# A change to a kernel

A Trainium2 kernel in raw Bass. Each change is traced through the code before it is run; then its result is given, and at the end why.

## The inputs

The reference program's inputs, by name, type and shape:

~~~text
x: float32 [6250, 128]
src: int32 [106250]
dst: int32 [106250]
edge_attr_16: float32 [106250, 16]
edge_attr_3: float32 [106250, 3]
edge_weight: float32 [106250]
edge_weight1: float32 [106250, 1]
L0_gnn_Wq: float32 [128, 128]
L0_gnn_bq: float32 [128]
L0_gnn_Wk: float32 [128, 128]
L0_gnn_bk: float32 [128]
L0_gnn_Wv: float32 [128, 128]
L0_gnn_bv: float32 [128]
L0_gnn_We1: float32 [128, 1]
L0_gnn_be1: float32 [128]
L0_gnn_We2: float32 [8, 128]
L0_gnn_be2: float32 [8]
L0_gnn_Wo: float32 [128, 128]
L0_gnn_bo: float32 [128]
L0_gnn_ln_g: float32 [128]
L0_gnn_ln_b: float32 [128]
L1_gnn_W_l: float32 [128, 128]
L1_gnn_b_l: float32 [128]
L1_gnn_W_r: float32 [128, 128]
L1_gnn_b_r: float32 [128]
L1_gnn_att: float32 [4, 32]
L1_gnn_bias: float32 [128]
L2_gnn_W: float32 [128, 128]
L2_gnn_att_src: float32 [128]
L2_gnn_att_dst: float32 [128]
L2_gnn_bias: float32 [128]
L2_gnn_gamma: float32 [128]
L2_gnn_beta: float32 [128]
L3_gnn_Wr0: float32 [128, 128]
L3_gnn_br0: float32 [128]
L3_gnn_Ws0: float32 [128, 128]
L3_gnn_Wr1: float32 [128, 128]
L3_gnn_br1: float32 [128]
L3_gnn_Ws1: float32 [128, 128]
~~~

## The kernel

This version passes the check below. Parts that the changes do not touch are left out, as marked.

~~~python
from contextlib import ExitStack, contextmanager
import concourse.bass as bass
from concourse import mybir
P = 128
N = 6250
E = 106250
D = 128
NB = 50
NP = NB * P
G = 7
R = 126
W = G * P
T = R * G
EP = T * P
SLOTS = 3
# ... lines 16 to 19 left out
HB = 50
# ... lines 21 to 30 left out
class Stage:
    def __init__(self, nc, name, stack):
        self.nc, self.name, self.stack, self.sems = nc, name, stack, []
    def sem(self, name):
        s = self.nc.alloc_semaphore(f"{self.name}_{name}")
        self.sems.append(s)
        return s
    def sb(self, name, shape, dt=F32):
        return self.stack.enter_context(self.nc.sbuf_tensor(f"{self.name}_{name}", shape, dt))
    def ps(self, name, shape, dt=F32):
        return self.stack.enter_context(self.nc.psum_tensor(f"{self.name}_ps_{name}", shape, dt))
# ... lines 42 to 44 left out
        st = Stage(nc, name, stack)
# ... lines 46 to 48 left out
class Chain:
    def __init__(self, eng, sem):
        self.eng, self.sem, self.n = eng, sem, 0
    def __call__(self, ins):
        self.n += 1
        ins.then_inc(self.sem, 1)
        self.eng.wait_ge(self.sem, self.n)
def pipelined(eng, rounds, slots, prepare, finish):
    def steps(i, more):
# ... lines 58 to 64 left out
    with eng.Fori(0, rounds - 1) as i:
        steps(i, True)
    steps(rounds - 1, False)
def over_tiles(ap, inner):
    g = ap.shape[1]
    return ap.rearrange("p (g o) -> p g o", o=1).to_broadcast([ap.shape[0], g, inner])
def per_tile(ap, g=G):
    return ap.rearrange("p (o n) -> p o n", o=1).to_broadcast([ap.shape[0], g, ap.shape[1]])
def group(col, gi, width=1):
    return col[:, bass.ds(gi * (G * width), G * width)]
class Order:
    def __init__(self, nc, name, keep):
# ... lines 77 to 82 stand in the diff
        self.rel_bf = sb("rel_bf", [P, T], BF16)
        self.base = sb("base", [1, R * 8], I32)
        self.weight = sb("weight", [P, T])
        self.start = sb("start", [R, W])
        self.end = sb("end", [R, W])
        self.has_start = sb("has_start", [1, R])
        self.has_end = sb("has_end", [1, R])
def constants(nc, keep, orders):
    class C:
        pass
    c = C()
    sb = lambda n, s, dt=F32: keep.enter_context(nc.sbuf_tensor(f"const_{n}", s, dt))
    c.ident, c.ident_bf = sb("ident", [P, P]), sb("ident_bf", [P, P], BF16)
# ... lines 96 to 104 stand in the diff
                pool.memset(c.ident[:], 0.0).then_inc(ident_ready, 1)
                pool.wait_ge(ident_ready, 1)
                pool.affine_select(out=c.ident[:], in_=c.ident[:], compare_op=ALU.not_equal, fill=1.0, base=0,
                                   pattern=[[-1, P]], channel_multiplier=1).then_inc(ident_ready, 1)
                pool.iota(c.lane[:], [[0, 1]], base=0, channel_multiplier=1,
                          allow_small_or_imprecise_dtypes=True).then_inc(made, 1)
                pool.iota(c.column[:], [[1, P]], base=0, channel_multiplier=0,
                          allow_small_or_imprecise_dtypes=True).then_inc(made, 1)
                pool.memset(c.ones[:], 1.0).then_inc(ones_ready, 1)
                pool.wait_ge(ones_ready, 1)
                pool.affine_select(out=c.before[:], in_=c.ones[:], compare_op=ALU.is_ge, fill=0.0, base=-1,
# ... lines 116 to 132 stand in the diff
        key, other = st.sb("key", [P, T], I32), st.sb("other", [P, T], I32)
        weight, real = st.sb("weight", [P, T]), st.sb("real", [P, T])
        bits = st.sb("bits", [P, T], I32)
        lo_bf, hi, hi_bf = (st.sb(n, [P, T], BF16) for n in ("lo_bf", "hi", "hi_bf"))
# ... lines 137 to 143 left out
        ps_counts, ps_sums = st.ps("counts", [P, 512]), st.ps("sums", [P, 512])
        loaded, steps, paid, split = (st.sem(n) for n in ("loaded", "steps", "paid", "split"))
        cleared, hot_ready, hot_used, counted, copied, summed = (
            st.sem(n) for n in ("cleared", "hot_ready", "hot_used", "counted", "copied", "summed"))
        with nc.Block() as block:
# ... lines 149 to 164 left out
            def _(dve):
                link = Chain(dve, steps)
# ... lines 167 to 172 left out
                link(dve.tensor_scalar(hi_bf[:], hi[:], float(P), None, ALU.mult))
# ... lines 174 to 179 left out
                if not counted_before:
                    dve.sem_inc(hot_used, 2)
                    with dve.Fori(0, R // 2) as i:
                        for s in range(2):
                            gi = 2 * i + s
                            dve.wait_ge(hot_used, gi + 1)
                            dve.tensor_tensor(one_lo[:, s], per_tile(c.column[:]), over_tiles(group(lo_bf, gi), P),
                                              ALU.is_equal).then_inc(hot_ready, 1)
                            dve.tensor_tensor(one_hi[:, s], per_tile(c.column[:, 0:HB]), over_tiles(group(hi, gi), HB),
                                              ALU.is_equal).then_inc(hot_ready, 1)
                    dve.wait_ge(hot_ready, 2 * R)
                dve.wait_ge(summed, 1)
                link(dve.tensor_copy(totals[:], ps_sums[:, 64:64 + HB]))
                link(dve.tensor_tensor_scan(upto[:], c.ones[:, 0:HB], totals[:], 0.0, ALU.mult, ALU.add))
# ... lines 194 to 196 left out
            def _(pe):
                pe.wait_ge(cleared, 1)
                pe.matmul(ps_counts[:, 0:HB], zero[:], zero[:, 0:HB], start=True, stop=True, skip_group_check=True)
                if not counted_before:
                    with pe.Fori(0, R // 2) as i:
                        for s in range(2):
                            gi = 2 * i + s
                            pe.wait_ge(hot_ready, 2 * gi + 2)
                            for j in range(G):
                                mm = pe.matmul(ps_counts[:, 0:HB], one_lo[:, s, j, :], one_hi[:, s, j, :],
                                               start=False, stop=True, skip_group_check=True)
                            mm.then_inc(hot_used, 1)
# ... lines 209 to 211 left out
                pe.matmul(ps_sums[:, 64:64 + HB], c.ones[:], counts[:], start=True, stop=True).then_inc(summed, 1)
# ... lines 213 to 218 left out
        ps_lo, ps_key = st.ps("lo", [P, 8, P]), st.ps("key", [P, 8, P])
        ps_run, ps_look = st.ps("run", [P, 512]), st.ps("look", [P, G, 64])
        (spread, keys_read, lo_t_ready, ran, snapped, looked, picked_s, look_read, ranked, placed, staged, slot_free,
         pool_go, at_ready) = (
            st.sem(n) for n in ("spread", "keys_read", "lo_t", "ran", "snapped", "looked", "picked", "look_read",
                                "ranked", "placed", "staged", "slot_free", "pool_go", "at_ready"))
        hot2_ready = st.sem("hot2_ready")
        scattered = [st.sem(f"scattered{s}") for s in range(2)]
        if count_next is not None:
            next_one_lo, next_one_hi = st.sb("next_one_lo", [P, 2, G, P], BF16), st.sb("next_one_hi", [P, 2, G, HB], BF16)
            next_ready, next_copied = st.sem("next_ready"), st.sem("next_copied")
        with nc.Block() as block:
            @block.tensor
            def _(pe):
                def spread_keys(i, s):
                    gi = 2 * i + s
                    pe.wait_ge(keys_read, gi + 1)
                    for j in range(G):
# ... lines 237 to 241 left out
                        mm = pe.matmul(ps_key[:, j, :], b, c.ident_bf[:], start=False, stop=True)
                    mm.then_inc(spread, 1)
# ... lines 244 to 262 left out
                pe.matmul(ps_run[:, 0:HB], c.ident[:], first[:], start=True, stop=True,
# ... lines 264 to 278 left out
            def _(dve):
                def compare(i, s):
                    gi = 2 * i + s
                    dve.tensor_tensor(one_lo[:, s], per_tile(c.column[:]), over_tiles(group(lo_bf, gi), P),
                                      ALU.is_equal).then_inc(hot2_ready, 1)
                    dve.tensor_tensor(one_hi[:, s], per_tile(c.column[:, 0:HB]), over_tiles(group(hi, gi), HB),
                                      ALU.is_equal).then_inc(hot2_ready, 1)
                    if count_next is not None:
                        dve.tensor_tensor(next_one_lo[:, s], per_tile(c.column[:]), over_tiles(group(next_lo, gi), P),
                                          ALU.is_equal).then_inc(next_ready, 1)
                        dve.tensor_tensor(next_one_hi[:, s], per_tile(c.column[:, 0:HB]),
                                          over_tiles(group(next_hi, gi), HB), ALU.is_equal).then_inc(next_ready, 1)
# ... lines 291 to 293 left out
                    for j in range(G):
                        dve.scalar_tensor_tensor(same[:, j, :], ps_key[:, j, :], pay[:, bass.ds(gi * G + j, 1), 0],
                                                 c.before[:], ALU.is_equal, ALU.mult,
# ... lines 297 to 299 left out
                def place(i, s):
                    gi = 2 * i + s
                    dve.wait_ge(looked, gi * G + G)
                    dve.tensor_tensor(picked[:], one_hi[:, s], ps_look[:, :, 0:HB], ALU.mult).then_inc(look_read, 1)
# ... lines 304 to 316 left out
            def _(pool):
                with pool.Fori(0, R // 2) as i:
                    for s in range(2):
# ... lines 320 to 323 left out
                        for j in range(G):
                            pool.indirect_dma_start(
                                o.payload, bass.IndirectOffsetOnAxis(ap=at_i[:, s, j:j + 1].bitcast(U32), axis=0),
# ... lines 327 to 332 left out
                        sp.wait_ge(scattered[s], 16 * G * (i + 1))
                        sp.sem_inc(slot_free, 1)
    with stage(nc, f"rows_{o.name}") as st:
        rows = st.sb("rows", [R, W, 4])
        key, rel = st.sb("key", [R, W]), st.sb("rel", [R, W])
# ... lines 338 to 343 stand in the diff
        with nc.Block() as block:
            @block.sync
            def _(sp):
                sp.dma_start(rows[:].rearrange("r w f -> r (w f)"),
                             o.payload.rearrange("(r w) f -> r (w f)", w=W)).then_inc(loaded, 16)
                sp.wait_ge(steps, 2)
                with nc.allow_non_contiguous_dma(reason="one key per row"):
                    sp.dma_start(last_key[1:R, :], edge_keys[0:R - 1, W - 1, 0:1]).then_inc(loaded, 16)
                    sp.dma_start(next_key[0:R - 1, :], edge_keys[1:R, 0, 0:1]).then_inc(loaded, 16)
                sp.wait_ge(based, 1)
                sp.dma_start(o.base_dram.rearrange("o (r g) -> (o r) g", g=8), base_i[:]).then_inc(based2, 16)
# ... lines 355 to 366 stand in the diff
                link(dve.tensor_copy(base_i[:, 0:G], firsts))
# ... lines 368 to 373 stand in the diff
                link(dve.tensor_tensor(o.end[:, W - 1:W], key[:, W - 1:W], next_key[0:R, :], ALU.not_equal))
                link(dve.tensor_reduce(flag[:, 0:1], o.start[:], AX.X, ALU.max))
                link(dve.tensor_reduce(flag[:, 1:2], o.end[:], AX.X, ALU.max))
                dve.wait_ge(turned, 1)
                link(dve.tensor_copy(o.has_start[:], ps_flag[0:1, 0, 0:R]))
# ... lines 379 to 385 stand in the diff
            (rows[:, :, 1], [o.other[:, 0:T]]), (rel[:], [o.rel[:], o.rel_bf[:]]), (rows[:, :, 2], [o.weight[:]])])
        if o.real is not None:
            with stage(nc, f"real_{o.name}") as st2:
                done = st2.sem("done")
# ... lines 390 to 395 left out
def rows_to_columns(nc, c, name, pairs):
    with stage(nc, name) as st:
        ps = st.ps("turn", [P, 2, 8, P])
        turned, copied = st.sem("turned"), st.sem("copied")
        with nc.Block() as block:
            @block.tensor
            def _(pe):
                done = 0
                for n, (row, cols) in enumerate(pairs):
                    if n >= 2:
                        pe.wait_ge(copied, sum(len(x) for _, x in pairs[:n - 1]))
                    for g in range(G):
                        mm = pe.transpose(ps[:, n % 2, g, 0:R], row[:, g * P:(g + 1) * P], c.ident[0:R, 0:R])
                    mm.then_inc(turned, 1)
            @block.scalar
            def _(act):
                for n, (row, cols) in enumerate(pairs):
                    act.wait_ge(turned, n + 1)
                    for col in cols:
                        act.copy(col.rearrange("p (r g) -> p g r", g=G),
                                 ps[:, n % 2, 0:G, 0:R]).then_inc(copied, 1)
                act.wait_ge(copied, sum(len(x) for _, x in pairs))
def load_weights(nc, name, loads):
    with stage(nc, name) as st:
        loaded = st.sem("loaded")
# ... lines 421 to 429 left out
def transpose_weights(nc, c, name, pairs):
    with stage(nc, name) as st:
        ps = st.ps("turn", [P, len(pairs), 512])
        turned, copied = st.sem("turned"), st.sem("copied")
        with nc.Block() as block:
            @block.tensor
            def _(pe):
                for n, (dst, src) in enumerate(pairs):
                    k, m = src.shape
                    pe.transpose(ps[0:m, n, 0:k], src, c.ident[0:k, 0:k]).then_inc(turned, 1)
            @block.vector
            def _(dve):
                for n, (dst, src) in enumerate(pairs):
                    k, m = src.shape
                    dve.wait_ge(turned, n + 1)
                    dve.tensor_copy(dst, ps[0:m, n, 0:k]).then_inc(copied, 1)
                dve.wait_ge(copied, len(pairs))
def node_tables(nc, c, name, x, weight, bias, out_w, tables, dots=None):
    with stage(nc, name) as st:
        xs, xt, y = st.sb("xs", [P, 2, CB, D]), st.sb("xt", [P, 2, CB, D]), st.sb("y", [P, 2, CB, out_w])
        prod, dot = st.sb("prod", [P, CB, D]), st.sb("dot", [P, 2, CB])
        ps_t, ps_y = st.ps("t", [P, 8, P]), st.ps("y", [P, CB, 512])
        xs_ready, turned, xt_ready, multiplied, y_ready, dot_ready, slot_free = (
            st.sem(n) for n in ("xs_ready", "turned", "xt_ready", "multiplied", "y_ready", "dot_ready", "slot_free"))
        stored = [st.sem(f"stored{s}") for s in range(2)]
        n_st = len(tables) + (dots is not None)
        with nc.Block() as block:
            @block.scalar
            def _(act):
                with act.Fori(0, NC // 2) as i:
                    for s in range(2):
                        n = 2 * i + s
                        act.wait_ge(multiplied, n + 1)
                        act.copy(xs[:, s], x[:, bass.ds(n * CB, CB), :]).then_inc(xs_ready, 1)
# ... lines 464 to 466 left out
            def _(pe):
                pe.sem_inc(multiplied, 2)
                with pe.Fori(0, NC // 2) as i:
                    for s in range(2):
                        n = 2 * i + s
                        pe.wait_ge(xs_ready, n + 1)
                        for q in range(CB):
                            mm = pe.transpose(ps_t[:, q, :], xs[:, s, q, :], c.ident[:])
                        mm.then_inc(turned, 1)
                        pe.wait_ge(xt_ready, n + 1)
                        pe.wait_ge(y_ready, n + 1)
                        for q in range(CB):
                            mm = pe.matmul(ps_y[:, q, 0:out_w], xt[:, s, q, :], weight, start=True, stop=True)
                        mm.then_inc(multiplied, 1)
            @block.vector
            def _(dve):
                dve.sem_inc(y_ready, 1)
                with dve.Fori(0, NC // 2) as i:
                    for s in range(2):
# ... lines 486 to 490 left out
                        else:
                            dve.tensor_tensor(y[:, s], ps_y[:, :, 0:out_w], per_tile(bias, CB), ALU.add).then_inc(y_ready, 1)
                        if dots is not None:
                            dve.wait_ge(y_ready, n + 2)
                            dve.tensor_tensor(prod[:], y[:, s, :, 0:D], per_tile(dots[0], CB),
                                              ALU.mult).then_inc(dot_ready, 1)
# ... lines 497 to 517 left out
def edge_scores(nc, c, o, name, table, table_w, window, window_w, spill, spill_at, scores, heads, mode, k):
    with stage(nc, name) as st:
        idx = st.sb("idx", [P, SLOTS, G], I32)
        rel = st.sb("rel", [P, SLOTS, G], BF16)
# ... lines 522 to 526 left out
        ps_rel, ps_x = st.ps("rel", [P, 8, P]), st.ps("x", [P, 8, P])
        (idx_staged, rel_staged, spread, hot_ready, expanded, consumed, reduced, scored, spill_done, pool_go, multiplied,
         leaked) = (
            st.sem(n) for n in ("idx_staged", "rel_staged", "spread", "hot_ready", "expanded", "consumed", "reduced",
                                "scored", "spill_done", "pool_go", "multiplied", "leaked"))
        gathered, win_loaded, spilled = ([st.sem(f"{n}{s}") for s in range(SLOTS)]
                                         for n in ("gathered", "win_loaded", "spilled"))
        bias_mode = mode == "dot"
        if bias_mode:
            length = st.sb("length", [P, SLOTS, G])
            hidden, warm = st.sb("hidden", [P, G, P]), st.sb("warm", [P, 1])
            warmed = st.sem("warmed")
            ps_len, ps_bias = st.ps("len", [P, 8, P]), st.ps("bias", [P, G, H0])
            len_staged, len_spread, hid_ready, biased = (
                st.sem(n) for n in ("len_staged", "len_spread", "hid_ready", "biased"))
        with nc.Block() as block:
            @block.scalar
            def _(act):
                def columns_and_windows(i, s):
                    gi = SLOTS * i + s
                    act.wait_ge(consumed, gi + 1)
                    act.copy(rel[:, s], group(o.rel_bf, gi)).then_inc(rel_staged, 1)
                    if bias_mode:
                        act.copy(length[:, s], group(o.weight, gi)).then_inc(len_staged, 1)
                    _, base = nc.values_load_multi_w_load_instructions(
                        o.base[0:1, bass.ds(gi * 8, 8)], engines=[act.engine], min_val=0, max_val=N,
                        skip_runtime_bounds_check_because="keys are node numbers")
                    with nc.allow_non_contiguous_dma(reason="a row of one value per node"):
                        for j in range(G):
                            act.dma_start(win[:, s, j, :], window[bass.ds(base[j], P), :]).then_inc(win_loaded[s], 16)
# ... lines 557 to 597 left out
            def _(pe):
                def spread_columns(i, s):
                    gi = SLOTS * i + s
                    pe.wait_ge(rel_staged, gi + 1)
                    pe.wait_ge(hot_ready, gi + 1)
                    for j in range(G):
                        mm = pe.matmul(ps_rel[:, j, :], rel[:, s, j:j + 1].to_broadcast([P, P]), c.ident_bf[:],
                                       start=True, stop=True)
                    mm.then_inc(spread, 1)
                    if bias_mode:
                        pe.wait_ge(len_staged, gi + 1)
                        pe.wait_ge(hid_ready, gi + 1)
                        for j in range(G):
                            mm = pe.matmul(ps_len[:, j, :], length[:, s, j:j + 1].to_broadcast([P, P]), c.ident[:],
                                           start=True, stop=True)
                        mm.then_inc(len_spread, 1)
                def expand_windows(i, s):
                    gi = SLOTS * i + s
                    pe.wait_ge(hot_ready, gi + 2)
                    pe.wait_ge(win_loaded[s], (16 * G) * (i + 1))
                    pe.wait_ge(consumed, gi + SLOTS)
                    for j in range(G):
                        mm = pe.matmul(ps_x[:, j, 0:window_w], hot_t[:, s, j, :], win[:, s, j, :], start=True, stop=True)
                    mm.then_inc(expanded, 1)
                    if bias_mode:
                        pe.wait_ge(hid_ready, gi + 2)
                        pe.wait_ge(scored, gi + 1)
                        for j in range(G):
                            mm = pe.matmul(ps_bias[:, j, :], hidden[:, j, :], k["we2t"], start=True, stop=True)
                        mm.then_inc(biased, 1)
# ... lines 628 to 631 left out
            def _(dve):
                def one_hot(i, s):
                    gi = SLOTS * i + s
                    dve.wait_ge(spread, gi + 1)
                    dve.tensor_scalar(hot_t[:, s], ps_rel[:, 0:G, :], c.lane[:, 0:1], None,
                                      ALU.is_equal).then_inc(hot_ready, 1)
                def score(i, s):
# ... lines 639 to 643 left out
                    out = scores[:, bass.ds(gi * (G * heads), G * heads)]
                    if mode == "dot":
                        dve.tensor_tensor(prod[:], ps_x[:, 0:G, :], rows[:, s, :, 0:D], ALU.mult).then_inc(consumed, 1)
# ... lines 647 to 651 left out
                        dve.scalar_tensor_tensor(out, red[:], 1.0 / (D // heads) ** 0.5,
                                                 ps_bias[:].rearrange("p g h -> p (g h)"),
                                                 ALU.mult, ALU.add).then_inc(scored, 1)
                    elif mode == "gat2":
                        dve.tensor_tensor(prod[:], ps_x[:, 0:G, :], rows[:, s], ALU.add).then_inc(consumed, 1)
                        dve.wait_ge(consumed, gi + (SLOTS + 1))
                        dve.scalar_tensor_tensor(act_m[:], prod[:], 0.2, prod[:], ALU.mult, ALU.max).then_inc(leaked, 1)
                        dve.wait_ge(leaked, gi + 1)
                        dve.tensor_tensor(prod[:], act_m[:], per_tile(k["att"]), ALU.mult).then_inc(multiplied, 1)
# ... lines 661 to 663 left out
                    else:
                        dve.tensor_tensor(prod[:], rows[:, s], per_tile(k["att"]), ALU.mult).then_inc(multiplied, 1)
# ... lines 666 to 670 left out
                        dve.scalar_tensor_tensor(out, act_m[:, 0, 0:G], 0.2, act_m[:, 0, 0:G],
                                                 ALU.mult, ALU.max).then_inc(scored, 1)
# ... lines 673 to 675 left out
                dve.sem_inc(hot_ready, 1)
# ... lines 677 to 679 left out
def weighted_sum(nc, c, o, name, acc, alpha, heads, spill=None, table=None):
    with stage(nc, name) as st:
        rows = st.sb("rows", [P, SLOTS, G, D])
        hot, msg = st.sb("hot", [P, SLOTS, G, P]), st.sb("msg", [P, SLOTS, G, D])
        idx = st.sb("idx", [P, SLOTS, G], I32)
        ps_sum = st.ps("sum", [P, SLOTS, 8, P])
        per_slot = lambda n: [st.sem(f"{n}{s}") for s in range(SLOTS)]
        loaded, ready, hot_ready, summed = (per_slot(n) for n in ("loaded", "ready", "hot_ready", "summed"))
        pool_go, joined = st.sem("pool_go"), st.sem("joined")
        parts = [acc, st.sb("odd", [P, NP])]
# ... lines 690 to 697 stand in the diff
            w = alpha[:, bass.ds((SLOTS * i + s) * (G * heads), G * heads)]
            eng.tensor_tensor(msg[:, s].rearrange("p g (h d) -> p (g h) d", h=heads),
                              rows[:, s].rearrange("p g (h d) -> p (g h) d", h=heads),
                              over_tiles(w, D // heads), ALU.mult).then_inc(ready[s], 1)
        with nc.Block() as block:
            if spill is not None:
                @block.sync
# ... lines 705 to 710 stand in the diff
                @block.gpsimd
                def _(pool):
                    for s in range(SLOTS):
                        pool.sem_inc(ready[s], 1)
                    with pool.Fori(0, R // SLOTS) as i:
                        for s in range(SLOTS):
                            pool.wait_ge(summed[s], i + 1)
# ... lines 718 to 720 left out
                    for s in range(SLOTS):
                        pool.wait_ge(ready[s], R // SLOTS + 1)
                @block.scalar
                def _(act):
# ... lines 725 to 737 stand in the diff
                    with act.Fori(0, R // SLOTS) as i:
                        for s in range(SLOTS):
                            act.wait_ge(ready[s], i + 1)
                            act.copy(idx[:, s], group(o.other, SLOTS * i + s)).then_inc(idx_staged[s], 1)
                @block.gpsimd
                def _(pool):
                    with pool.Fori(0, R // SLOTS) as i:
                        for s in range(SLOTS):
                            pool.wait_ge(idx_staged[s], i + 1)
                            pool.sem_inc(pool_go, 1)
                            for j in range(G):
                                pool.indirect_dma_start(
                                    rows[:, s, j, :], None, table,
                                    bass.IndirectOffsetOnAxis(ap=idx[:, s, j:j + 1].bitcast(U32), axis=0)
                                ).then_inc(loaded[s], 16)
            @block.vector
            def _(dve):
                def gathered_messages(i, s):
                    dve.tensor_tensor(hot[:, s], per_tile(c.column[:]), over_tiles(group(o.rel, SLOTS * i + s), P),
                                      ALU.is_equal).then_inc(hot_ready[s], 1)
                    dve.wait_ge(loaded[s], (16 * G) * (i + 1))
                    messages(dve, i, s)
                def add(i, s):
                    _, base = nc.values_load_multi_w_load_instructions(
                        o.base[0:1, bass.ds((SLOTS * i + s) * 8, 8)], engines=[dve.engine], min_val=0, max_val=N,
                        skip_runtime_bounds_check_because="keys are node numbers")
                    dve.wait_ge(summed[s], i + 2)
                    for j in range(G):
                        at = parts[j % 2][:, bass.ds(base[j], P)]
# ... lines 767 to 783 left out
                for last in last_of:
                    dve.wait_ge(added[SLOTS - 1][last], R // SLOTS + 1)
                dve.tensor_tensor(acc[:], acc[:], parts[1][:], ALU.add).then_inc(joined, 1)
                dve.wait_ge(joined, 1)
            @block.tensor
# ... lines 789 to 801 stand in the diff
                    for last in last_of:
                        pe.wait_ge(added[s][last], i + 1)
                    for j in range(G):
                        mm = pe.matmul(ps_sum[:, s, j, :], msg[:, s, j, :], hot[:, s, j, :], start=True, stop=True)
                    mm.then_inc(summed[s], 1)
                for s in range(SLOTS):
                    pe.sem_inc(summed[s], 1)
                if spill is None:
                    with pe.Fori(0, R // SLOTS) as i:
# ... lines 811 to 816 stand in the diff
    with stage(nc, name) as st:
        e, f, g = st.sb("e", [R, heads, W]), st.sb("f", [R, W]), st.sb("g", [R, W])
        keep, keep_end, neg = st.sb("keep", [R, W]), st.sb("keep_end", [R, W]), st.sb("neg", [R, W])
        r_keep, r_keep_end, r_neg = st.sb("r_keep", [1, R]), st.sb("r_keep_end", [1, R]), st.sb("r_neg", [1, R])
        last, carry = st.sb("last", [R, 1]), st.sb("carry", [R, 1])
        chain_row = st.sb("chain_row", [1, R + 1])
        col_max, max_row, neg_max = st.sb("col_max", [R, H0]), st.sb("max_row", [1, H0]), st.sb("neg_max", [R, H0])
        ps_row, ps_col, ps_turn = st.ps("row", [P, 512]), st.ps("col", [P, 512]), st.ps("turn", [P, 2, 8, P])
        (steps, turned, copied, last_ready, row_turned, row_ready, col_turned, exp_in, exp_out, max_in, max_t, max_row_s,
         max_all, done) = (
            st.sem(n) for n in ("steps", "turned", "copied", "last_ready", "row_turned", "row_ready", "col_turned",
# ... lines 828 to 830 left out
        with nc.Block() as block:
            @block.tensor
            def _(pe):
                for h in range(heads):
                    if h >= 2:
                        pe.wait_ge(copied, h - 1)
                    for t in range(G):
                        mm = pe.transpose(ps_turn[0:R, h % 2, t, :], cols[:, t, h, :], c.ident[:])
                    mm.then_inc(turned, 1)
                if first:
                    for h in range(heads):
                        pe.wait_ge(max_in, 1)
                        mm = pe.transpose(ps_col[0:1, 0:R] if h % 2 else ps_row[0:1, 0:R], col_max[:, h:h + 1],
                                          c.ident[0:R, 0:R])
                        mm.then_inc(max_t, 1)
                        pe.wait_ge(max_row_s, h + 1)
                    pe.matmul(ps_row[0:R, 0:heads], c.ones[0:1, 0:R], max_row[0:1, 0:heads],
                              start=True, stop=True).then_inc(max_all, 1)
                    pe.wait_ge(done, 1)
                for n in range(n_carry):
                    pe.wait_ge(last_ready, n + 1)
                    pe.transpose(ps_row[0:1, 0:R], last[:], c.ident[0:R, 0:R]).then_inc(row_turned, 1)
                    pe.wait_ge(row_ready, n + 1)
                    row = chain_row[0:1, 0:R] if n % 2 == 0 else chain_row[0:1, 1:R + 1]
                    pe.transpose(ps_col[0:R, 0:1], row, c.ident[0:1, 0:1]).then_inc(col_turned, 1)
            @block.scalar
            def _(act):
# ... lines 858 to 860 left out
                for h in range(heads):
                    act.wait_ge(exp_in, h + 1)
                    if first:
                        act.activation(e[:, h], e[:, h], ACT.Exp, bias=neg_max[:, h:h + 1]).then_inc(exp_out, 1)
# ... lines 865 to 868 left out
            def _(dve):
                link = Chain(dve, steps)
# ... lines 871 to 888 left out
                def whole(out, tmp):
                    link(dve.tensor_tensor(tmp, tmp, o.end[:], ALU.mult))
                    scanned(out, keep_end, tmp, 0.0, ALU.mult, ALU.add, r_keep_end[:], True)
                link(dve.tensor_scalar(keep[:], o.start[:], -1.0, 1.0, ALU.mult, ALU.add))
                link(dve.tensor_scalar(keep_end[:], o.end[:], -1.0, 1.0, ALU.mult, ALU.add))
                link(dve.tensor_scalar(neg[:], o.start[:], -BIG, None, ALU.mult))
                link(dve.tensor_scalar(r_keep[:], o.has_start[:], -1.0, 1.0, ALU.mult, ALU.add))
                link(dve.tensor_scalar(r_keep_end[:], o.has_end[:], -1.0, 1.0, ALU.mult, ALU.add))
                link(dve.tensor_scalar(r_neg[:], o.has_start[:], -BIG, None, ALU.mult))
                dve.wait_ge(copied, heads)
                if first:
                    link(dve.tensor_scalar(neg[:], first["real"], BIG, -BIG, ALU.mult, ALU.add))
                    for h in range(heads):
                        link(dve.scalar_tensor_tensor(e[:, h], e[:, h], first["be2"][0:R, h:h + 1], first["cut"],
                                                      ALU.add, ALU.mult))
# ... lines 904 to 911 left out
                    dve.tensor_scalar(neg_max[:], ps_row[0:R, 0:heads], -1.0, None, ALU.mult).then_inc(done, 1)
# ... lines 913 to 928 left out
        with stage(nc, name + "_turn") as st2:
            back, out = st2.sem("back"), st2.sem("out")
            with nc.Block() as block:
                @block.tensor
                def _(pe):
                    for h in range(heads):
                        if h >= 2:
                            pe.wait_ge(out, h - 1)
                        for t in range(G):
                            mm = pe.transpose(ps_turn[:, h % 2, t, 0:R], e[:, h, t * P:(t + 1) * P], c.ident[0:R, 0:R])
                        mm.then_inc(back, 1)
# ... lines 940 to 945 left out
def cutoff(nc, o, cut):
    with stage(nc, "cutoff") as st:
# ... lines 948 to 950 left out
        steps, turn_ready, sined = st.sem("steps"), st.sem("turn_ready"), st.sem("sined")
        two_pi = 6.283185307179586
        with nc.Block() as block:
# ... lines 954 to 969 left out
            def _(act):
                act.wait_ge(turn_ready, 1)
                act.activation(v[:], u[:], ACT.Sin, bias=half_pi[:, 0:1], scale=-two_pi).then_inc(sined, 1)
                act.wait_ge(sined, 1)
def batch_norm_relu(nc, acc, k):
    with stage(nc, "batch_norm") as st:
        sq = st.sb("sq", [P, N])
        m, scale, ss = st.sb("m", [P, 1]), st.sb("scale", [P, 1]), st.sb("ss", [P, 1])
        steps, centred, squared, scaled, out = (st.sem(n) for n in ("steps", "centred", "squared", "scaled", "out"))
        var_ready, rooted = st.sem("var_ready"), st.sem("rooted")
        a = acc[:, 0:N]
        with nc.Block() as block:
            @block.vector
            def _(dve):
                link = Chain(dve, steps)
                link(dve.tensor_scalar(a, a, k["bias"], None, ALU.add))
# ... lines 986 to 989 left out
                dve.wait_ge(squared, 1)
# ... lines 991 to 997 left out
            def _(act):
                act.wait_ge(centred, 1)
                act.activation(sq[:], a, ACT.Square, accum_out=ss[:, 0:1]).then_inc(squared, 1)
                act.wait_ge(squared, 1)
# ... lines 1002 to 1004 left out
                act.activation(a, a, ACT.Relu, bias=k["beta"], scale=scale[:, 0:1]).then_inc(out, 1)
                act.wait_ge(out, 1)
def node_update(nc, c, name, acc, x, mode, k):
    with stage(nc, name) as st:
# ... lines 1009 to 1012 left out
        var_ready, rs_ready, stats_go = st.sem("var_ready"), st.sem("rs_ready"), st.sem("stats_go")
        ps_y, ps_t = st.ps("y", [P, 2, 8, P]), st.ps("t", [P, 2, 8, P])
        at_ready, xs_ready, turned, xt_ready, multiplied, steps, slot_free, z_ready = (
            st.sem(n) for n in ("at_ready", "xs_ready", "turned", "xt_ready", "multiplied", "steps", "slot_free",
                                "z_ready"))
        z_free = st.sem("z_free")
        stored = [st.sem(f"stored{s}") for s in range(2)]
# ... lines 1020 to 1023 left out
        with nc.Block() as block:
            @block.scalar
            def _(act):
                def operands(i, s):
                    n = 2 * i + s
                    act.wait_ge(slot_free, n + 1)
                    act.copy(at[:, s].rearrange("p q d -> p (q d)"),
                             acc[:, bass.ds(n * (CB * P), CB * P)]).then_inc(at_ready, 1)
# ... lines 1032 to 1042 left out
            def _(pe):
                with pe.Fori(0, NC // 2) as i:
                    for s in range(2):
                        n = 2 * i + s
                        pe.wait_ge(at_ready, n + 1)
                        if own:
                            pe.wait_ge(xs_ready, n + 1)
                            for q in range(CB):
                                mm = pe.transpose(ps_t[:, s, q, :], xs[:, s, q, :], c.ident[:])
                            mm.then_inc(turned, 1)
                            pe.wait_ge(xt_ready, n + 1)
                        for q in range(CB):
                            out_q = ps_y[:, s, q, :]
                            if mode == "plain":
                                mm = pe.transpose(out_q, at[:, s, q, :], c.ident[:])
                            elif mode == "attend":
                                mm = pe.matmul(out_q, at[:, s, q, :], k["w"], start=True, stop=True)
                            else:
                                pe.matmul(out_q, at[:, s, q, :], k["wr"], start=True, stop=False)
                                mm = pe.matmul(out_q, xt[:, s, q, :], k["ws"], start=False, stop=True)
# ... lines 1063 to 1070 left out
                        def link(*several):
                            for ins in several:
                                count[0] += 1
                                ins.then_inc(steps, 1)
                            dve.wait_ge(steps, n * n_steps + count[0])
# ... lines 1076 to 1127 left out
def gnn_kernel(nc, out, x_in, src, dst, length, edge_weight, real, p):
    with ExitStack() as keep:
        sb = lambda n, s, dt=F32: keep.enter_context(nc.sbuf_tensor(n, s, dt))
# ... lines 1131 to 1176 left out
        column = lambda v: v.rearrange("(d o) -> d o", o=1)
# ... lines 1178 to 1265 left out
~~~

## The check

Each version is built for the chip and then run in the instruction-level simulator with its race detector on. The run must end, and the outputs must be finite and agree with the reference within bounds. A version can fail by a data race, a semaphore race, a deadlock, NaN or inf, wrong values, a read of memory that it has not written, or a refusal by the build. The simulator fills memory that was never written with NaN and refuses most reads of bytes that still belong to an earlier tile.

## Change 1, to the kernel above

~~~diff
--- before.py
+++ after.py
@@ -77,6 +77,7 @@
         self.name = name
         self.payload = nc.dram_tensor(f"payload_{name}", [EP, 4], F32).ap()
         self.base_dram = nc.dram_tensor(f"base_{name}", [1, R * 8], I32).ap()
+        self.rel_rows = nc.dram_tensor(f"rel_rows_{name}", [R, 8, P], BF16).ap()
         sb = lambda n, s, dt=F32: keep.enter_context(nc.sbuf_tensor(f"{name}_{n}", s, dt))
         self.other = sb("other", [P, T + SLOTS * G], I32)
         self.rel = sb("rel", [P, T])
@@ -96,9 +97,11 @@
     c.lane, c.column = sb("lane", [P, 1]), sb("column", [P, P])
     c.before, c.after = sb("before", [P, P]), sb("after", [P, P])
     c.ones = sb("ones", [P, P])
-    c.column_bf, c.minus_bf = sb("column_bf", [P, P], BF16), sb("minus_bf", [P, P], BF16)
+    c.minus_pick = sb("minus_pick", [8, G, P], BF16)
     with stage(nc, "constants") as st:
-        made, ones_ready, ident_ready, bf_ready = (st.sem(n) for n in ("made", "ones", "ident", "bf"))
+        pick = st.sb("pick", [8, G, P])
+        made, ones_ready, ident_ready, pick_ready, bf_ready = (
+            st.sem(n) for n in ("made", "ones", "ident", "pick_ready", "bf"))
         with nc.Block() as block:
             @block.gpsimd
             def _(pool):
@@ -116,17 +119,25 @@
                                    pattern=[[-1, P]], channel_multiplier=1).then_inc(made, 1)
                 pool.affine_select(out=c.after[:], in_=c.ones[:], compare_op=ALU.is_ge, fill=0.0, base=-1,
                                    pattern=[[1, P]], channel_multiplier=-1).then_inc(made, 1)
+                pool.iota(pick[:], [[0, G], [1, P]], base=0, channel_multiplier=0,
+                          allow_small_or_imprecise_dtypes=True).then_inc(pick_ready, 1)
+                pool.wait_ge(pick_ready, 1)
+                pool.affine_select(out=pick[:], in_=pick[:], compare_op=ALU.is_ge, fill=0.0, base=-7,
+                                   pattern=[[0, G], [0, P]], channel_multiplier=1).then_inc(pick_ready, 1)
+                pool.wait_ge(pick_ready, 2)
+                pool.affine_select(out=pick[:], in_=pick[:], compare_op=ALU.not_equal, fill=-1.0, base=0,
+                                   pattern=[[-1, G], [0, P]], channel_multiplier=1).then_inc(pick_ready, 1)
                 pool.wait_ge(made, 4)
             @block.vector
             def _(dve):
                 dve.wait_ge(ident_ready, 2)
                 dve.wait_ge(made, 4)
                 dve.tensor_copy(c.ident_bf[:], c.ident[:]).then_inc(bf_ready, 1)
-                dve.tensor_scalar(c.minus_bf[:], c.ident[:], -1.0, None, ALU.mult).then_inc(bf_ready, 1)
-                dve.tensor_copy(c.column_bf[:], c.column[:]).then_inc(bf_ready, 1)
+                dve.wait_ge(pick_ready, 3)
+                dve.tensor_copy(c.minus_pick[:], pick[:]).then_inc(bf_ready, 1)
                 for o in orders:
                     dve.memset(o.other[:, T:], 0).then_inc(bf_ready, 1)
-                dve.wait_ge(bf_ready, 3 + len(orders))
+                dve.wait_ge(bf_ready, 2 + len(orders))
     return c
 def sort_edges(nc, c, o, key_d, other_d, weight_d, real_d, counts, counted_before, count_next=None):
     with stage(nc, f"load_{o.name}") as st:
@@ -338,6 +349,7 @@
         last_key, next_key = st.sb("last_key", [P, 1]), st.sb("next_key", [P, 1])
         base_i = st.sb("base_i", [R, 8], I32)
         flag = st.sb("flag", [R, 2])
+        rel_ones = st.sb("rel_ones", [R, 8, P], BF16)
         loaded, steps, based, based2, turned = (st.sem(n) for n in ("loaded", "steps", "based", "based2", "turned"))
         edge_keys = o.payload.rearrange("(r w) f -> r w f", w=W)
         ps_flag = st.ps("flag", [P, 2, P])
@@ -355,12 +367,17 @@
                 sp.wait_ge(based2, 16)
                 sp.dma_start(o.base[:], o.base_dram).then_inc(based2, 16)
                 sp.wait_ge(based2, 32)
+                sp.wait_ge(steps, 8)
+                sp.dma_start(o.rel_rows.rearrange("r g e -> r (g e)"),
+                             rel_ones[:].rearrange("r g e -> r (g e)")).then_inc(based2, 16)
+                sp.wait_ge(based2, 48)
             @block.vector
             def _(dve):
                 link = Chain(dve, steps)
                 link(dve.memset(last_key[:], -1.0))
                 link(dve.memset(next_key[:], -1.0))
                 link(dve.memset(base_i[:], 0))
+                link(dve.memset(rel_ones[:], 1.0))
                 dve.wait_ge(loaded, 48)
                 link(dve.tensor_copy(key[:], rows[:, :, 0]))
                 firsts = key[:].rearrange("r (g e) -> r g e", e=P)[:, :, 0]
@@ -368,6 +385,7 @@
                 dve.sem_inc(based, 1)
                 link(dve.tensor_tensor(rel[:].rearrange("r (g e) -> r g e", e=P),
                                        key[:].rearrange("r (g e) -> r g e", e=P), over_tiles(firsts, P), ALU.subtract))
+                link(dve.tensor_copy(rel_ones[:, 0:G, :], rel[:].rearrange("r (g e) -> r g e", e=P)))
                 link(dve.tensor_tensor(o.start[:, 1:W], key[:, 1:W], key[:, 0:W - 1], ALU.not_equal))
                 link(dve.tensor_tensor(o.start[:, 0:1], key[:, 0:1], last_key[0:R, :], ALU.not_equal))
                 link(dve.tensor_tensor(o.end[:, 0:W - 1], key[:, 1:W], key[:, 0:W - 1], ALU.not_equal))
@@ -379,7 +397,7 @@
                 link(dve.tensor_copy(o.has_end[:], ps_flag[0:1, 1, 0:R]))
             @block.tensor
             def _(pe):
-                pe.wait_ge(steps, 12)
+                pe.wait_ge(steps, 14)
                 pe.transpose(ps_flag[0:1, 0, 0:R], flag[:, 0:1], c.ident[0:R, 0:R])
                 pe.transpose(ps_flag[0:1, 1, 0:R], flag[:, 1:2], c.ident[0:R, 0:R]).then_inc(turned, 1)
         rows_to_columns(nc, c, f"turn_{o.name}", [
@@ -690,8 +708,9 @@
         added = [[st.sem(f"added{s}_{j}") for j in range(G)] for s in range(SLOTS)]
         last_of = [(G - 1) // 2 * 2, (G - 2) // 2 * 2 + 1]
         if spill is not None:
-            square, ps_diff = st.sb("square", [P, G, P]), st.ps("diff", [P, 8, P])
-            differed, squared = st.sem("differed"), st.sem("squared")
+            ps_diff = st.ps("diff", [P, 8, P])
+            rel_rows = st.sb("rel_rows", [8, SLOTS, P], BF16)
+            differed, rel_loaded, squared = per_slot("differed"), per_slot("rel_loaded"), st.sem("squared")
         else:
             idx_staged = per_slot("idx_staged")
         def messages(eng, i, s):
@@ -705,6 +724,9 @@
                 def _(sp):
                     with sp.Fori(0, R // SLOTS) as i:
                         for s in range(SLOTS):
+                            sp.wait_ge(differed[s], i + 1)
+                            sp.dma_start(rel_rows[:, s, :], o.rel_rows[bass.ds(SLOTS * i + s, 1)]
+                                         .rearrange("r g e -> (r g) e")).then_inc(rel_loaded[s], 16)
                             sp.wait_ge(ready[s], i + 1)
                             sp.dma_start(rows[:, s].rearrange("p g d -> p (g d)"),
                                          spill[bass.ds((SLOTS * i + s) * P, P), :]).then_inc(loaded[s], 16)
@@ -725,13 +747,12 @@
                     with act.Fori(0, R // SLOTS) as i:
                         for s in range(SLOTS):
                             gi = SLOTS * i + s
-                            act.wait_ge(differed, gi + 1)
-                            act.activation(square[:], ps_diff[:, 0:G, :], ACT.Square).then_inc(squared, 1)
+                            act.wait_ge(differed[s], i + 2)
+                            act.wait_ge(summed[s], i + 1)
+                            act.activation(hot[:, s], ps_diff[:, 0:G, :], ACT.Square).then_inc(squared, 1)
                             act.wait_ge(squared, gi + 2)
-                            act.wait_ge(summed[s], i + 1)
-                            act.activation(hot[:, s], square[:], ACT.Relu, bias=c.ones[:, 0:1],
+                            act.activation(hot[:, s], hot[:, s], ACT.Relu, bias=c.ones[:, 0:1],
                                            scale=-1.0).then_inc(hot_ready[s], 1)
-                            act.wait_ge(hot_ready[s], i + 1)
             else:
                 @block.scalar
                 def _(act):
@@ -789,13 +810,12 @@
             def _(pe):
                 def differences(i, s):
                     gi = SLOTS * i + s
+                    pe.wait_ge(rel_loaded[s], 16 * (i + 1))
                     pe.wait_ge(squared, gi + 1)
                     for g0, g1 in ((0, 4), (4, G)):
-                        to = ps_diff[:, g0:g1, :]
-                        rel = o.rel_bf[:, bass.ds(gi * G + g0, g1 - g0)]
-                        pe.matmul(to, c.ident_bf[:], per_tile(c.column_bf[:], g1 - g0), start=True, stop=False)
-                        mm = pe.matmul(to, c.minus_bf[:], over_tiles(rel, P), start=False, stop=True)
-                    mm.then_inc(differed, 1)
+                        mm = pe.matmul(ps_diff[:, g0:g1, :], rel_rows[:, s, :], c.minus_pick[:, g0:g1, :],
+                                       start=True, stop=True)
+                    mm.then_inc(differed[s], 1)
                 def sums(i, s):
                     pe.wait_ge(hot_ready[s], i + 1)
                     pe.wait_ge(ready[s], i + 2)
@@ -811,6 +831,8 @@
                         for s in range(SLOTS):
                             sums(i, s)
                 else:
+                    for s in range(SLOTS):
+                        pe.sem_inc(differed[s], 1)
                     pe.sem_inc(squared, 1)
                     pipelined(pe, R // SLOTS, SLOTS, differences, sums)
 def segment_softmax(nc, c, o, name, scores, heads, first):
~~~

### Trace

1. The hunks, in order.
   - `Order` gains DRAM `rel_rows` [126, 8, 128] BF16.
   - `constants` drops `column_bf` and `minus_bf`. It adds `c.minus_pick` [8, 7, 128] BF16, a staged fp32 `pick` and semaphore `pick_ready`. The final `bf_ready` count becomes 2 + len(orders).
   - The `rows_` stage adds `rel_ones` [126, 8, 128] BF16, two chain links and one DMA on `based2`. PE's wait goes from 12 to 14.
   - `weighted_sum` drops `square`, adds SBUF `rel_rows` [8, 3, 128], and makes `differed` and `rel_loaded` per slot.
   - SP loads `rel_rows`. ACT squares straight into `hot` and loses one line, the trailing `hot_ready` wait; its `differed` wait becomes per slot.
   - PE does one matmul per bank and starts with `sem_inc(differed[s], 1)`.

2. What does `pick` hold? The iota pattern `[[0, G], [1, P]]` writes e at every (p, g, e). The first select, base -7 with multiplier 1 and `is_ge`, keeps p = 7 and puts 0 on partitions 0..6. The second, p - g `not_equal`, puts -1 where p = g. For p = 7, g stops at 6, so the row of e survives. GpSimd operations are chained by waits 1 and 2, and DVE waits for 3 before copying. The values -1 and 0..127 are exact in BF16. All of [8, 7, 128] is written before the read.

3. Counts in `constants`: `ident_bf` and `minus_pick` give 2, plus one memset per order. `bf_ready` reaches exactly 2 + len(orders). Pool's own end wait covers only `made`, but DVE's wait for `pick_ready` 3 covers the last select.

4. The chain in the `rows_` stage, counted by hand: four memsets (1-4), `key` (5), `base_i` (6), `rel` (7), `rel_ones` copy (8), start twice (9, 10), end twice (11, 12), flags (13, 14). PE's 14 is after both flags. SP's `wait_ge(steps, 8)` is after the copy. Could SP's wait for 8 starve DVE? DVE needs `loaded` 48, issued by SP earlier, and `sp.wait_ge(steps, 2)` is met by the first two memsets. There is no cycle.

5. Who writes DRAM `rel_rows`? The memset fills all eight rows of `rel_ones` with 1.0 and the copy replaces 0..6, ordered by the chain. The DMA covers 126 × 1024 elements, row 7 of ones included. `based2` goes 16, 32, 48 with a wait between each, as the Trainium skill's DMA page requires full multiples of 16 before data counts as landed. SP waits for 48 inside the block, so the bytes are there before a later stage reads.

6. Is the matmul the same function? The output at (edge m, g, e) is the sum over p of `rel_rows[p, s, m] * minus_pick[p, g, e]` = -rel[g, m] + 1·e. The removed pair gave column[e] - rel as well. The row of `rel` is r, and `o.base` is addressed at gi*8 from the same r, so group gi is row r and `SLOTS * i + s` picks the right one. BF16 rounding of `rel` is that of `rel_bf`.

7. Operand legality: stationary [8, 128] and moving [8, 4, 128] both start at partition 0, both BF16. Output 4 × 128 fp32 is 2048 bytes, bank 0 of `ps_diff`; the second, g 4..6, is 1536 bytes in bank 1. This keeps to the PSUM page's rule of one bank per matmul. `start=True` clears each bank separately and no group stays open. The DRAM slice [1, 8, 128] merges r and g with steps 1024 and 128, matching destination [8, 128].

8. `differed[s]` and `rel_loaded[s]` by hand, slot 0.
   - PE raises `differed[0]` to 1. SP at i = 0 waits for 1, loads, and `rel_loaded[0]` reaches 16. PE waits for 16, and the second matmul makes `differed[0]` 2. ACT waits for 2.
   - At i = 1 SP waits for 2, so the DMA overwrites the slot after the reading matmuls finished; `rel_loaded` goes to 32.
   - At i = 20 SP waits for 21, PE for 336, ACT for 22. At i = 41 SP waits for 42, PE for 672, ACT for 43.
   One DMA is in flight per slot and semaphore, so no partial counts mix. The only writer of `differed[s]` is PE.

9. `ps_diff` reuse: PE waits `squared` gi + 1, that is, its seed of 1 plus gi Squares. Group 5 waits for 6, so groups 0..4 have been read. ACT reads only after both matmuls, since matmuls complete in program order. Neither bank has both engines in it at once.

10. In-place `hot`: could Square write `hot[:, s]` while `sums` reads it? ACT now waits `summed[s]` i + 1 before the Square. With the seed, i = 1 needs 2, the completion of `sums(0, s)`. Relu reads what Square wrote after `squared` gi + 2, which counts the seed and this Square. ScalarE therefore has a semaphore between the two.

11. What did the dropped `act.wait_ge(hot_ready[s], i + 1)` guard? Formerly it kept the next Square off `square` while Relu read it. That buffer is gone. The next Square targets slot s + 1, and the next write to slot s waits for `summed[s]`, whose matmul waited for `hot_ready[s]`. At the end PE waits for the last Relu and DVE waits for `added` and `joined`. Closed.

12. Does the earlier `summed` wait create a cycle? The lines of `pipelined` are left out. Number groups g. Square(g) needs sums(g - 3), and differences(g + 1) needs Square(g). A cycle needs differences(g + 1) issued before sums(g - 3), a lead of four or more; with three slots the look-ahead that `SLOTS` implies is three at most, which is still safe.

13. SP now puts rel and rows loads on one queue. rel(g) sits behind rows(g - 1), which waits for messages(g - 4) on `ready`. Those need sums(g - 7) and an earlier rows load. That is looser than step 12, and rel(g) itself needs only differences(g - 3). For g = 0..2 the seeds of `differed` and `ready` open everything.

14. Space: `weighted_sum` loses 3584 bytes and gains 768. The constants grow by 1792 - 512 = 1280 bytes, and the `rows_` stage by 2048. Growth is small. New semaphores are five net per spill stage. No printed line still uses `column_bf` or `minus_bf`. New names differ: DRAM `rel_rows_<order>` against SBUF `<stage>_rel_rows`.

15. Weighing: no fault stands. The riskiest new access is Square writing straight into `hot[:, s]` that an earlier sum reads, closed by `act.wait_ge(summed[s], i + 1)` ahead of it. Next is the refill of `rel_rows[:, s, :]`, closed by `sp.wait_ge(differed[s], i + 1)`. What remains is the unseen look-ahead of `pipelined`. The forecast is a pass.

Verdict before the run: it passes the check (chance of passing: 86 in 100).

### Result

The version passed the check.

## Why change 1 passed

A near version was refused by the build:

~~~text
AssertionError: ran out of SBUF while allocating tensor sum0_square (dt.float32[128, 7, 128]); need 3584B, have 2336B (base=227008, top=229344)
  line 1285, in kernel: gnn_kernel(nc, out, aps["x"], aps["src"], aps["dst"], aps["length"], aps["weight"], aps["real"],
  line 1190, in gnn_kernel: weighted_sum(nc, c, by_src, "sum0", acc, scores, H0, spill=spill)
  line 711, in weighted_sum: square, ps_diff = st.sb("square", [P, G, P]), st.ps("diff", [P, 8, P])
  line 39, in sb: return self.stack.enter_context(self.nc.sbuf_tensor(f"{self.name}_{name}", shape, dt))
~~~

From that version to this one:

~~~diff
--- before.py
+++ after.py
@@ -709,5 +709,5 @@
         last_of = [(G - 1) // 2 * 2, (G - 2) // 2 * 2 + 1]
         if spill is not None:
-            square, ps_diff = st.sb("square", [P, G, P]), st.ps("diff", [P, 8, P])
+            ps_diff = st.ps("diff", [P, 8, P])
             rel_rows = st.sb("rel_rows", [8, SLOTS, P], BF16)
             differed, rel_loaded, squared = per_slot("differed"), per_slot("rel_loaded"), st.sem("squared")
@@ -749,10 +749,9 @@
                             gi = SLOTS * i + s
                             act.wait_ge(differed[s], i + 2)
-                            act.activation(square[:], ps_diff[:, 0:G, :], ACT.Square).then_inc(squared, 1)
+                            act.wait_ge(summed[s], i + 1)
+                            act.activation(hot[:, s], ps_diff[:, 0:G, :], ACT.Square).then_inc(squared, 1)
                             act.wait_ge(squared, gi + 2)
-                            act.wait_ge(summed[s], i + 1)
-                            act.activation(hot[:, s], square[:], ACT.Relu, bias=c.ones[:, 0:1],
+                            act.activation(hot[:, s], hot[:, s], ACT.Relu, bias=c.ones[:, 0:1],
                                            scale=-1.0).then_inc(hot_ready[s], 1)
-                            act.wait_ge(hot_ready[s], i + 1)
             else:
                 @block.scalar
~~~

Space was the tightest point. The near version kept `square` ([P, G, P], fp32) beside the new constants and `rel_rows`. The message reports base 227008, top 229344, so 2336 bytes were free where 7 × 128 × 4 = 3584 were needed, a shortfall of 1248. The passing version drops `square` and squares straight into `hot[:, s]`, so that request is gone. `rel_rows` (3 × 128 × 2 = 768 bytes) comes after it and fits in 2336. The rule, from the message, is the build's refusal when a tensor exceeds the space left.

Reusing `hot` moves the hazard: Square now overwrites a slot that `sums` reads. `act.wait_ge(summed[s], i + 1)` ahead of the Square closes it. PE's seed loop, which runs before `pipelined`, adds 1 per slot, so at i = 1 the wait for 2 needs the matmuls of `sums(0, s)` to be complete. `act.wait_ge(squared, gi + 2)` orders Square before Relu on the same bytes. The dropped wait on `hot_ready[s]` guarded the shared `square`, which no longer exists.

That the `summed` wait is needed is read from the code; the near version's run shows only the space fault.

On a chip. No chip run of this version is shown, and a pass in the simulator leaves that open.

The trace in hindsight. The forecast was right. Step 10 settles the reuse of `hot`, and step 11 the dropped wait. The byte counts of step 14 are right, but "Growth is small" is too weak a ground on space: before `square` was dropped, the near version lacked 1248 bytes at the request for `square` alone, so space was the margin to total. Its "loses 3584 bytes and gains 768" is correct and is what fits. Step 13's chain, messages(g - 4) after sums(g - 7), agrees with `pool.wait_ge(summed[s], i + 1)` and its seed, though Pool's `messages` call itself stands on left-out lines. Step 12 rests on the left-out body of `pipelined`; the pass settles its deadlock doubt.

To carry over. When a scratch buffer is dropped for space by computing in place in a multi-slot operand, check that the wait for that slot's last reader now precedes the first write, and that any wait dropped guarded only the removed buffer.
